# Rescheduling the hand-over from the last retention supers to the first batch's second layer norm, shared expert and weight splits across PE, ACT, DVE and Pool

A Trainium2 kernel in raw Bass, reviewed for correctness before it was run.

## The reference

~~~python
import numpy as np
import jax
import jax.numpy as jnp
def _softmax(x, axis=-1):
    return jax.nn.softmax(x, axis=axis)
def _gelu(x):
    return jax.nn.gelu(x, approximate=True)
def _silu(x):
    return jax.nn.silu(x)
def _sigmoid(x):
    return jax.nn.sigmoid(x)
def _layernorm(x, axis=-1, eps=1e-05):
    m = jnp.mean(x, axis=axis, keepdims=True)
    v = jnp.var(x, axis=axis, keepdims=True)
    return (x - m) / jnp.sqrt(v + eps)
def _scatter_add(tgt, idx, src, axis=0):
    return tgt.at[idx].add(src)
def _segment_sum(src, seg, n):
    return jax.ops.segment_sum(src, seg, n)
kernel_name = 'mk_seq_preln_d1_jaxref_r4_61c83c'
def setup_inputs(seed: int=0):
    np.random.seed(seed)
    _w = jnp.asarray
    def _L0_attn_setup():
        import jax, jax.numpy as jnp
        import numpy as np
        D_MODEL = 256
        N_HEADS = 16
        D_HEAD = D_MODEL // N_HEADS
        B, T = (2, 512)
        EPS = 1e-05
        key = jax.random.key(seed)
        ks = jax.random.split(key, 5)
        s = 1.0 / np.sqrt(D_MODEL)
        return {'x': jax.random.normal(ks[0], (B, T, D_MODEL), dtype=jnp.float32), 'W_q': jax.random.normal(ks[1], (D_MODEL, D_MODEL), dtype=jnp.float32) * s, 'W_k': jax.random.normal(ks[2], (D_MODEL, D_MODEL), dtype=jnp.float32) * s, 'W_v': jax.random.normal(ks[3], (D_MODEL, D_MODEL), dtype=jnp.float32) * s, 'W_o': jax.random.normal(ks[4], (D_MODEL, D_MODEL), dtype=jnp.float32) * s, 'gn_weight': jnp.ones((D_MODEL,), dtype=jnp.float32), 'gn_bias': jnp.zeros((D_MODEL,), dtype=jnp.float32)}
    _L0_attn_in = _L0_attn_setup()
    def _L0_ffn_setup():
        import jax, jax.numpy as jnp
        import numpy as np
        E = 8
        TOPK = 2
        PRIME = 11
        HASH_OFF = 7919
        N_SHARED = 1
        key = jax.random.key(seed)
        ks = jax.random.split(key, 8)
        B, T, C, Hs, Hr = (4, 2048, 256, 512, 256)
        sc = lambda k, shape, fan: jax.random.normal(k, shape, jnp.float32) * fan ** (-0.5)
        return {'x': jax.random.normal(ks[0], (B, T, C), jnp.float32), 't_emb': jax.random.normal(ks[1], (B, C), jnp.float32), 'sw1': sc(ks[2], (C, Hs), C), 'sb1': jnp.zeros((Hs,), jnp.float32), 'sw3': sc(ks[3], (C, Hs), C), 'sb3': jnp.zeros((Hs,), jnp.float32), 'sw2': sc(ks[4], (Hs, C), Hs), 'sb2': jnp.zeros((C,), jnp.float32), 'w1': sc(ks[5], (E, C, Hr), C), 'b1': jnp.zeros((E, Hr), jnp.float32), 'w2': sc(ks[6], (E, Hr, C), Hr), 'b2': jnp.zeros((E, C), jnp.float32)}
    _L0_ffn_in = _L0_ffn_setup()
    _d = {'L0_attn_x': _L0_attn_in['x'], 'L0_attn_W_q': _L0_attn_in['W_q'], 'L0_attn_W_k': _L0_attn_in['W_k'], 'L0_attn_W_v': _L0_attn_in['W_v'], 'L0_attn_W_o': _L0_attn_in['W_o'], 'L0_attn_gn_weight': _L0_attn_in['gn_weight'], 'L0_attn_gn_bias': _L0_attn_in['gn_bias'], 'L0_ffn_t_emb': _L0_ffn_in['t_emb'], 'L0_ffn_sw1': _L0_ffn_in['sw1'], 'L0_ffn_sb1': _L0_ffn_in['sb1'], 'L0_ffn_sw3': _L0_ffn_in['sw3'], 'L0_ffn_sb3': _L0_ffn_in['sb3'], 'L0_ffn_sw2': _L0_ffn_in['sw2'], 'L0_ffn_sb2': _L0_ffn_in['sb2'], 'L0_ffn_w1': _L0_ffn_in['w1'], 'L0_ffn_b1': _L0_ffn_in['b1'], 'L0_ffn_w2': _L0_ffn_in['w2'], 'L0_ffn_b2': _L0_ffn_in['b2']}
    _x0 = _d['L0_attn_x']
    _d['L0_attn_x'] = jax.random.normal(jax.random.fold_in(jax.random.key(seed), 1), (4, 1024, 256), dtype=_x0.dtype)
    del _x0
    return _d
def reference(L0_attn_x, L0_attn_W_q, L0_attn_W_k, L0_attn_W_v, L0_attn_W_o, L0_attn_gn_weight, L0_attn_gn_bias, L0_ffn_t_emb, L0_ffn_sw1, L0_ffn_sb1, L0_ffn_sw3, L0_ffn_sb3, L0_ffn_sw2, L0_ffn_sb2, L0_ffn_w1, L0_ffn_b1, L0_ffn_w2, L0_ffn_b2):
    def _L0_attn_ref(x, W_q, W_k, W_v, W_o, gn_weight, gn_bias):
        import jax, jax.numpy as jnp
        import numpy as np
        D_MODEL = 256
        N_HEADS = 16
        D_HEAD = D_MODEL // N_HEADS
        B, T = (2, 512)
        EPS = 1e-05
        b, t, dm = x.shape
        h, dh = (N_HEADS, D_HEAD)
        gammas = 1.0 - 2.0 ** (-5.0 - jnp.arange(h, dtype=jnp.float32))
        q = (x @ W_q.T).reshape(b, t, h, dh)
        k = (x @ W_k.T).reshape(b, t, h, dh)
        v = (x @ W_v.T).reshape(b, t, h, dh)
        idx = jnp.arange(t)
        diff = idx[:, None] - idx[None, :]
        pow_ = jnp.maximum(diff, 0).astype(jnp.float32)
        decay = jnp.where(diff >= 0, gammas[:, None, None] ** pow_, 0.0)
        scale = jnp.sqrt(jnp.float32(dh))
        attn = jnp.einsum('bihd,bjhd->bhij', q, k) * decay[None] / scale
        y = jnp.einsum('bhij,bjhd->bihd', attn, v)
        mean = y.mean(axis=(1, 3), keepdims=True)
        var = y.var(axis=(1, 3), keepdims=True)
        yn = (y - mean) / jnp.sqrt(var + EPS)
        yn = yn.reshape(b, t, dm) * gn_weight + gn_bias
        return yn @ W_o.T
    def _L0_ffn_ref(x, t_emb, sw1, sb1, sw3, sb3, sw2, sb2, w1, b1, w2, b2):
        import jax, jax.numpy as jnp
        import numpy as np
        E = 8
        TOPK = 2
        PRIME = 11
        HASH_OFF = 7919
        N_SHARED = 1
        B, T, C = x.shape
        N = B * T
        xf = x.reshape(N, C)
        shared = jax.nn.silu(xf @ sw1 + sb1) * (xf @ sw3 + sb3) @ sw2 + sb2
        tok = jnp.arange(N)
        out = jnp.zeros((N, C), x.dtype)
        for k in range(TOPK):
            exp_ids = (tok * PRIME + k * HASH_OFF) % E
            sort_idx = jnp.argsort(exp_ids)
            xs = xf[sort_idx].reshape(E, N // E, C)
            h = jax.nn.gelu(jnp.einsum('enc,ech->enh', xs, w1) + b1[:, None, :], approximate=False)
            y = jnp.einsum('enh,ehc->enc', h, w2) + b2[:, None, :]
            out = out.at[sort_idx].add(y.reshape(N, C))
        out = out / TOPK
        return ((shared + out) / (N_SHARED + 1)).reshape(B, T, C)
    x = L0_attn_x
    x = x + _L0_attn_ref(_layernorm(x, axis=-1), L0_attn_W_q, L0_attn_W_k, L0_attn_W_v, L0_attn_W_o, L0_attn_gn_weight, L0_attn_gn_bias)
    x = x + _L0_ffn_ref(_layernorm(x, axis=-1), L0_ffn_t_emb, L0_ffn_sw1, L0_ffn_sb1, L0_ffn_sw3, L0_ffn_sb3, L0_ffn_sw2, L0_ffn_sb2, L0_ffn_w1, L0_ffn_b1, L0_ffn_w2, L0_ffn_b2)
    return x
_drawn_inputs = setup_inputs
def setup_inputs(seed=0):
    import zlib
    import numpy as np
    out = dict(_drawn_inputs(seed))
    spreads = {'L0_attn_gn_weight': (1.0, 0.2),
     'L0_attn_gn_bias': (0.0, 0.1),
     'L0_ffn_sb1': (0.0, 0.375),
     'L0_ffn_sb3': (0.0, 0.393),
     'L0_ffn_sb2': (0.0, 0.1),
     'L0_ffn_b1': (0.0, 0.503),
     'L0_ffn_b2': (0.0, 0.341)}
    factors = {}
    for name, (base, spread) in spreads.items():
        noise = np.random.default_rng([zlib.crc32(name.encode()), seed]).standard_normal(out[name].shape)
        drawn = base * np.exp(spread * noise) if base else spread * noise
        out[name] = jnp.asarray(drawn.astype(out[name].dtype))
    for name, factor in factors.items():
        out[name] = (out[name] * factor).astype(out[name].dtype)
    return out
~~~

## The kernel before

This version passed the check below.

Parts that the change does not touch are left out, as marked.

~~~python
from contextlib import ExitStack
import concourse.bass as bass
from concourse import mybir
F32 = mybir.dt.float32
F32R = mybir.dt.float32r
ALU = mybir.AluOpType
ACT = mybir.ActivationFunctionType
P = 128
NBATCH, T, D = 4, 1024, 256
CB = D // P
NH, DH = 16, 16
EPS = 1e-5
SUPER = 256
NSUP = T // SUPER
TILES = SUPER // P
CH = 64
CPS = SUPER // CH
CPB = T // CH
GROUPS = NH * DH // P
PAIRS = 4
NE = 8
HS, HR = 512, 256
MS, MR = HS // P, HR // P
HALF = T // 2
ORDER = [NE - 1] + list(range(NE - 1))
MASK_COLS = dict(ident=(0, P), blockmask=(P, 2 * P), headmean=(2 * P, 3 * P), causal=(3 * P, 3 * P + CH),
                  parity=(3 * P + CH, 3 * P + CH + 2))
MASK_W = 3 * P + CH + 2
class SplitWeight:
    def __init__(self, nc, ctx, name, shape, lo_first=False):
        if not lo_first:
            self.hi = ctx.enter_context(nc.sbuf_tensor(name + "_hi", shape, F32R))
        with nc.sbuf_tensor(name + "_raw", shape, F32) as self.raw:
            pass
        self.lo = ctx.enter_context(nc.sbuf_tensor(name + "_lo", shape, F32R))
        if lo_first:
            self.hi = ctx.enter_context(nc.sbuf_tensor(name + "_hi", shape, F32R))
    def flat(self, part, first=0, end=None):
        a = part[:, first:end]
        return a.rearrange("p a b -> p (a b)") if len(a.shape) == 3 else a.rearrange("p a b c -> p (a b c)")
def ahead(b, s, k):
    return b + (s + k) // NSUP, (s + k) % NSUP
def moe_retention(nc, xa, xs, wattn, gnw, gnb, sw1, sw3, sw2, w1, w2, sb1, sb3, b1, sb2, b2, decay, masks, out):
    x1_dram = nc.dram_tensor("x1_scratch", [NBATCH, P, NE * D], F32).ap()
    last = NBATCH - 1
    with ExitStack() as ctx:
        def sem(name):
            return ctx.enter_context(nc.semaphore(name))
        banks = [ctx.enter_context(nc.psum_tensor(f"bank{i}", [P, 512], F32)) for i in range(8)]
        p_bank, s_bank, y_bank = banks[0:2], banks[2], banks[3:5]
        a_bank, b_bank, c_bank = banks[5:8]
        last_out_bank = (c_bank, y_bank[0], y_bank[1], s_bank)
        h1_bank, h3_bank = (a_bank, p_bank[0]), (b_bank, p_bank[1])
        e_bank, o_bank = (*y_bank, a_bank, b_bank), (s_bank, c_bank)
        def sb(name, shape, dt=F32, stack=ctx):
            return stack.enter_context(nc.sbuf_tensor(name, shape, dt))
        sw1_split = SplitWeight(nc, ctx, "sw1", [P, CB, HS])
        sw3_split = SplitWeight(nc, ctx, "sw3", [P, CB, HS])
        wo_split = SplitWeight(nc, ctx, "wo", [P, 1, CB, D])
        msk = sb("msk", [P, MASK_W])
        gn_w = sb("gn_w", [P, GROUPS])
        gn_b = sb("gn_b", [P, GROUPS])
        minus_half = sb("minus_half", [P, 4])
# ... lines 64 to 122 left out
        w2_split = SplitWeight(nc, ctx, "w2", [P, NE, MR, D])
        ghi = [sb("ghi0", [P, MS, HALF], F32R), ghi1]
        glo = [sb("glo0", [P, MS, HALF], F32R), glo1]
        def const(name):
            return msk[:, slice(*MASK_COLS[name])]
        def by_chunks(a):
            return a[:].rearrange("p g (c j) -> p c g j", c=CPS)
        def t_bank(h):
            return p_bank[0] if isinstance(h, int) and h == 1 else a_bank
        def t2_bank(b, j):
            if isinstance(b, int) and b == 0:
                return (a_bank, b_bank, c_bank, c_bank)[j]
            return (a_bank, b_bank, p_bank[0], p_bank[1])[j]
        def expert_buffer(e):
            return 3 if e == NE - 1 else e % 3
        ident, blockmask, headmean, causal, parity = (const(n) for n in ("ident", "blockmask", "headmean", "causal", "parity"))
        wo_hi, wo_lo = wo_split.hi[:, 0], wo_split.lo[:, 0]
        x_landed = [sem(f"x_landed{i}") for i in range(NSUP)]
        w_landed = [sem(f"w{n}_landed") for n in "qkvo"]
        dec0_landed, dec_landed, msk_landed, gn_landed = (sem(n) for n in ("dec0_landed", "dec_landed", "msk_landed", "gn_landed"))
        xres_landed, x1_stored = sem("xres_landed"), sem("x1_stored")
        whi_ready, wlo_ready, cleared, half_set = (sem(n) for n in ("whi_ready", "wlo_ready", "cleared", "half_set"))
# ... lines 145 to 174 left out
        def _(sp):
# ... lines 176 to 188 left out
            for dst, src in ((s1b, sb1), (s3b, sb3), (r1b, b1)):
                sp.dma_start(dst[:], src).then_inc(c2_landed, 16)
            sp.dma_start(slot_bias[:], b2.partition_broadcast(P)).then_inc(bias_landed, 16)
            sp.dma_start(sbias[:], sb2.partition_broadcast(P)).then_inc(bias_landed, 16)
# ... lines 193 to 201 left out
            def store(b):
                for half in range(2):
                    sp.wait_ge(o_ready, b * NE + 4 * (half + 1))
                    at = slice(4 * half, 4 * half + 4)
                    sp.dma_start(out[b].rearrange("p (s d) -> p s d", s=NE)[:, at, :], xr[:, at, :]).then_inc(stored, 16)
# ... lines 207 to 235 left out
        def _(pe):
# ... lines 237 to 301 left out
            def retain(b, s, c):
# ... lines 303 to 315 left out
                for g in range(GROUPS):
                    for p in range(PAIRS):
                        mm = nc.tensor.matmul(y_bank[c % 2][32 * p:32 * p + 32, g * CH:(g + 1) * CH],
                                              vexp[s % 2][:, c, g * PAIRS + p, :], pm[c % 2][:, g * PAIRS + p, :],
                                              start=(m == 0 and g == 0), stop=True, skip_group_check=True)
                mm.then_inc(y_done, 1)
                if m == CPB - 1:
                    return
# ... lines 324 to 326 left out
                for g in range(GROUPS):
                    mm = nc.tensor.matmul(s_bank[:, g * P:(g + 1) * P], ktok[s % 2][lo:lo + CH, t, g, :],
                                          vtok[s % 2][lo:lo + CH, t, g, :], start=(m == 0 and g == 0), stop=True,
                                          skip_group_check=True)
                mm.then_inc(s_done, 1)
            def head_means(b):
                pe.wait_ge(kT_ready, (b + 1) * NSUP if isinstance(b, int) and b == last else b * NSUP + (NSUP + 2))
                pe.wait_ge(gn_aggr, b + 1)
                nc.tensor.matmul(c_bank[:, 0:GROUPS], headmean, y_mv[:, :, 0], start=True, stop=True).then_inc(gn_mean, 1)
            def head_vars(b):
                pe.wait_ge(gn_e, b + 1)
                nc.tensor.matmul(c_bank[:, 8:8 + GROUPS], headmean, y_e[:], start=True, stop=True).then_inc(gn_var, 1)
            def output(b, j, bank):
                if j == 0:
# ... lines 341 to 343 left out
                for i in range(2):
                    at = (2 * j + i) * P
                    w = [(yhi[:, c, at:at + P], ylo[:, c, at:at + P]) for c in range(CB)]
                    mm = split_product(bank[:, i * D:(i + 1) * D], w, [(wo_hi[:, c, :], wo_lo[:, c, :]) for c in range(CB)])
                mm.then_inc(o_done, 1)
            def step(b, s, norm=False, out=False):
                static = isinstance(b, int)
# ... lines 351 to 354 left out
                for c in range(CPS):
# ... lines 356 to 363 left out
                    retain(b, s, c)
                    if c == 1 and more[2]:
                        transpose_x(*ahead(b, s, 2))
                    if norm and c == 0:
                        head_means(b - 1)
                    if norm and c == 1:
                        head_vars(b - 1)
                    if out and c < 2:
                        output(b - 1, c, c_bank)
                    if not more[1]:
                        if c == 0:
                            for j in range(3):
                                transpose_x2(0, j)
                        if c == 2:
                            transpose_x2(0, 3)
                            pe.wait_ge(c2_landed, 48)
                            pe.wait_ge(sw13_lo, 2)
                            shared(0, 0)
                if out:
                    pe.wait_ge(x1_ready, b * 4)
            def transpose_x2(b, j):
                half, c = j // CB, j % CB
                if isinstance(b, int) and b == 0:
                    if j == 3:
                        pe.wait_ge(x2lo_ready, 3)
                elif j == 0:
                    pe.wait_ge(gelu_ready, b * NE)
                if c == 0:
                    pe.wait_ge(xn2_ready, b * 2 + (half + 1))
                for t in range(4):
                    mm = nc.tensor.transpose(t2_bank(b, j)[:, t * P:(t + 1) * P],
                                             xl[:, 4 * half + t, c * P:(c + 1) * P], ident)
                mm.then_inc(t2_done, 1)
            def shared(b, i):
                half, m = i // MS, i % MS
                if i == 0:
                    pe.wait_ge(x2lo_ready, b * 4 + 2)
                elif i == 1:
                    pe.wait_ge(x2lo_ready, b * 4 + 4)
                x = [(x2hi[:, c, half * HALF:(half + 1) * HALF], x2lo[:, c, half * HALF:(half + 1) * HALF]) for c in range(CB)]
                for w13, bank, done, read in ((sw1_split, h1_bank, h1_done, sil_ready), (sw3_split, h3_bank, h3_done, gf_ready)):
# ... lines 405 to 408 left out
            def expert(b, q):
# ... lines 410 to 416 left out
                for m in range(MR):
                    w = [(w1_split.hi[:, e, c, m * P:(m + 1) * P], w1_split.lo[:, e, c, m * P:(m + 1) * P]) for c in range(CB)]
                    mm = split_product(e_bank[q % 4][:, m * 2 * P:(m + 1) * 2 * P], w, x)
                mm.then_inc(e_done, 1)
            def slot(b, s):
                if s in (0, 4):
# ... lines 423 to 454 left out
            step(0, 0)
            step(0, 1)
            with pe.Fori(0, NBATCH - 1) as b:
                step(b, 2)
                step(b, 3)
                step(b + 1, 0, norm=True)
                step(b + 1, 1, out=True)
            step(NBATCH - 1, 2)
            step(NBATCH - 1, 3)
            pe.wait_ge(x2lo_ready, 4)
            head_means(last)
            shared(0, 1)
            head_vars(last)
            for i in range(2, MS + 1):
                shared(0, i)
            for j in range(4):
                output(last, j, last_out_bank[j])
            for i in range(MS + 1, 2 * MS):
                shared(0, i)
            pe.wait_ge(x1_ready, NBATCH * 4)
            pe.wait_ge(w1_lo, 4)
            pe.wait_ge(w2_lo, 3)
            with pe.Fori(0, last) as b:
# ... lines 478 to 482 left out
        def _(act):
            def high_x(b, s):
                h = b * NSUP + s
                act.wait_ge(t_done, h + 1)
                nc.scalar.activation(xhi[:].rearrange("p c t -> p (c t)"), t_bank(h)[:], ACT.Copy).then_inc(xhi_ready, 1)
            def copy_v(b, s):
                h = b * NSUP + s
# ... lines 490 to 498 left out
            def copy_k(b, s):
                h = b * NSUP + s
                act.wait_ge(kt_done, h + 1)
                nc.scalar.activation(ktok[s % 2][:].rearrange("p t g n -> p (t g n)"), b_bank[:], ACT.Copy).then_inc(ktok_copied, 1)
            def spread_q(b, s):
                h = b * NSUP + s
                act.wait_ge(qT_ready, h + 1)
                for p in range(PAIRS):
                    at = slice(32 * p, 32 * p + 32)
                    cp = nc.scalar.activation(qexp_hi[s % 2][at, :, :, p, :], qT[s % 2][at].rearrange("p g (c i) -> p c g i", c=CPS),
                                              ACT.Copy)
                cp.then_inc(qexp_hi_ready, 1)
            def copy_y(b, s, c):
                n = (b * NSUP + s) * CPS + c
# ... lines 513 to 516 left out
                nc.scalar.activation(dst,
                                     y_bank[c % 2][:, 0:GROUPS * CH].rearrange("p (g i) -> p g i", g=GROUPS),
                                     ACT.Copy).then_inc(y_copied, 1)
            def normalise_y(b):
                act.wait_ge(gn_ready, b + 1)
                act.wait_ge(y0_moved, b + 1)
                for g in range(GROUPS):
                    nc.scalar.activation(yn[:, g, :].rearrange("p (s k u) -> p s k u", s=NE, k=CPB),
                                         yT[:, g, :].rearrange("p (k s u) -> p s k u", s=NE, k=CPB),
                                         ACT.Identity, bias=y_b[:, g:g + 1], scale=y_a[:, g:g + 1]).then_inc(yn_ready, 1)
            def high_y(b, g):
                act.wait_ge(yn_ready, b * GROUPS + (g + 1))
                nc.scalar.activation(yhi[:, g, :], yn[:, g, :], ACT.Copy).then_inc(yhi_ready, 1)
            def step(b, s, norm=False, out=False):
                static = isinstance(b, int)
                g = b * NSUP + s
                more = [not (static and g + k >= NBATCH * NSUP) for k in range(3)]
                if more[1]:
                    spread_q(*ahead(b, s, 1))
                    copy_v(*ahead(b, s, 1))
                copy_y(b, s, 0)
                if not more[1]:
                    high_x2(0, 0)
                copy_y(b, s, 1)
                if more[2]:
                    high_x(*ahead(b, s, 2))
                if not more[1]:
                    high_x2(0, 1)
                    high_x2(0, 2)
                copy_y(b, s, 2)
                if more[1]:
                    copy_k(*ahead(b, s, 1))
                else:
                    high_x2(0, 3)
                    silu(0, 0)
                copy_y(b, s, 3)
                if norm:
                    normalise_y(b - 1)
                    for g in range(GROUPS):
                        high_y(b - 1, g)
                if not more[1]:
                    high_w1(0)
                    high_w1(1)
            def high_w1(part):
                if part == 0:
                    act.wait_ge(w1_landed, 16)
                es = slice(part * NE // 2, (part + 1) * NE // 2)
                nc.scalar.activation(w1_split.hi[:, es], w1_split.raw[:, es], ACT.Copy).then_inc(w1_hi, 1)
            def high_w2(part):
                if part == 0:
                    act.wait_ge(w2_landed, 16)
                es = slice(part * NE // 2, (part + 1) * NE // 2)
                nc.scalar.activation(w2_split.hi[:, es], w2_split.raw[:, es], ACT.Copy, scale=0.25).then_inc(w2_hi, 1)
            def high_x2(b, j):
                half, c = j // CB, j % CB
                act.wait_ge(t2_done, b * 4 + (j + 1))
                cp = nc.scalar.activation(x2hi[:, c, half * HALF:(half + 1) * HALF], t2_bank(b, j)[:], ACT.Copy)
                if half == 0:
                    cp = nc.scalar.activation(x2hi[:, c, T:T + P], t2_bank(b, j)[:, 0:P], ACT.Copy)
                cp.then_inc(x2hi_ready, 1)
            def silu(b, i):
                m = i % MS
                act.wait_ge(h1_done, b * 8 + (i + 1))
                if i >= 2:
                    act.wait_ge(gf_ready, b * 8 + (i - 1))
                nc.scalar.activation(sil[i % 2][:], h1_bank[i % 2][:], ACT.Silu, bias=s1b[:, m:m + 1]).then_inc(sil_ready, 1)
            def high_gate(b, i):
                act.wait_ge(gf_ready, b * 8 + (i + 1))
                nc.scalar.activation(ghi[i // MS][:, i % MS, :], gf[i % 3][:], ACT.Copy).then_inc(ghi_ready, 1)
            def experts(b, more):
                for q in range(NE):
# ... lines 588 to 597 left out
                    act.wait_ge(gelu_ready, b * NE + (q + 1))
                    nc.scalar.activation(ehi[expert_buffer(e)][:], hf[q % 2][:], ACT.Copy).then_inc(ehi_ready, 1)
                    if q == 1:
                        high_gate(b, 2 * MS - 1)
# ... lines 602 to 606 left out
            for i in range(3):
                act.wait_ge(w_landed[i], 16)
                nc.scalar.activation(wqkv_split.hi[:, i], wqkv_split.raw[:, i], ACT.Copy).then_inc(whi_ready, 1)
                if i == 1:
                    high_x(0, 0)
# ... lines 612 to 617 left out
            act.wait_ge(w_landed[3], 16)
            nc.scalar.activation(wo_hi, wo_split.raw[:, 0], ACT.Copy).then_inc(whi_ready, 1)
            step(0, 0)
            act.wait_ge(sw13_landed, 32)
            for w in (sw1_split, sw3_split):
                nc.scalar.activation(w.hi[:], w.raw[:], ACT.Copy).then_inc(sw13_hi, 1)
            step(0, 1)
            with act.Fori(0, NBATCH - 1) as b:
                step(b, 2)
                step(b, 3)
                step(b + 1, 0, norm=True)
                step(b + 1, 1, out=True)
            step(NBATCH - 1, 2)
            step(NBATCH - 1, 3)
            silu(0, 1)
            normalise_y(last)
            silu(0, 2)
            high_gate(0, 0)
            high_y(last, 0)
            silu(0, 3)
            high_y(last, 1)
            high_gate(0, 1)
            silu(0, 4)
            high_gate(0, 2)
            high_gate(0, 3)
            act.wait_ge(sw2_landed, 16)
            nc.scalar.activation(sw2_split.hi[:], sw2_split.raw[:], ACT.Copy, scale=0.5).then_inc(sw2_hi, 1)
            high_w2(0)
            high_w2(1)
            for i in range(5, 8):
                silu(0, i)
                high_gate(0, i - 1)
            act.wait_ge(x1_stored, NBATCH * 16)
# ... lines 651 to 658 left out
        def _(dve):
# ... lines 660 to 674 left out
            def ln_apply(b, s):
# ... lines 676 to 680 left out
                ts.then_inc(xn_ready, 1)
            def spread_k_hi(b, s):
                h = b * NSUP + s
                dve.wait_ge(kT_ready, h + 1)
# ... lines 685 to 687 left out
            def spread_k_lo(b, s, odd):
# ... lines 689 to 693 left out
                if odd:
                    tt.then_inc(keo_ready, 1)
            def low_x(b, s):
                h = b * NSUP + s
                dve.wait_ge(xhi_ready, h + 1)
                nc.vector.tensor_tensor(xlo[:].rearrange("p c t -> p (c t)"), t_bank(h)[:],
                                        xhi[:].rearrange("p c t -> p (c t)").bitcast(F32), ALU.subtract).then_inc(xlo_ready, 1)
            def decay_qk(b, s, i):
                h = b * NSUP + s
                dst, bank, done, ready = ((qT, b_bank, q_done, qT_ready), (kT, c_bank, k_done, kT_ready))[i]
                dve.wait_ge(done, h + 1)
                nc.vector.tensor_tensor(dst[s % 2][:], bank[:].rearrange("p (g t) -> p g t", g=GROUPS),
                                        dec[:, i, :, s * SUPER:(s + 1) * SUPER], ALU.mult).then_inc(ready, 1)
            def mask_scores(b, s, c):
                n = (b * NSUP + s) * CPS + c
                dve.wait_ge(sc_done, n + 1)
# ... lines 710 to 728 left out
            def gn_spread(b):
                dve.wait_ge(gn_mean, b + 1)
                nc.vector.tensor_copy(y_mh[:], c_bank[:, 0:GROUPS])
                nc.vector.tensor_tensor(y_d[:], c_bank[:, 0:GROUPS], y_mv[:, :, 0], ALU.subtract).then_inc(gn_dev, 1)
                dve.wait_ge(gn_dev, b + 1)
                nc.vector.tensor_tensor(y_dd[:], y_d[:], y_d[:], ALU.mult).then_inc(gn_sq, 1)
                dve.wait_ge(gn_sq, b + 1)
                nc.vector.tensor_tensor(y_e[:], y_dd[:], y_mv[:, :, 1], ALU.add).then_inc(gn_e, 1)
            def gn_eps(b):
                dve.wait_ge(gn_var, b + 1)
                nc.vector.tensor_scalar(y_ve[:], c_bank[:, 8:8 + GROUPS], EPS, None, ALU.add).then_inc(gn_ve, 1)
            def gn_affine(b):
                dve.wait_ge(gn_rstd, b + 1)
                nc.vector.tensor_tensor(y_a[:], y_r[:], gn_w[:], ALU.mult).then_inc(gn_a, 1)
                dve.wait_ge(gn_a, b + 1)
                nc.vector.tensor_tensor(y_ma[:], y_mh[:], y_a[:], ALU.mult).then_inc(gn_ma, 1)
                dve.wait_ge(gn_ma, b + 1)
                nc.vector.tensor_tensor(y_b[:], gn_b[:], y_ma[:], ALU.subtract).then_inc(gn_ready, 1)
            def low_y(b, g):
                dve.wait_ge(yhi_ready, b * GROUPS + (g + 1))
                nc.vector.tensor_tensor(ylo[:, g, :], yn[:, g, :], yhi[:, g, :].bitcast(F32), ALU.subtract).then_inc(ylo_ready, 1)
            def residual(b, j, bank):
                if j == 0:
                    dve.wait_ge(xres_landed, (b + 1) * 16)
                dve.wait_ge(o_done, b * 4 + (j + 1))
                part = xres[:, 2 * j:2 * j + 2, :].rearrange("p s d -> p (s d)")
                nc.vector.tensor_tensor(part, bank[:], part, ALU.add).then_inc(x1_ready, 1)
            def step(b, s, norm=False, out=False):
                static = isinstance(b, int)
                g = b * NSUP + s
                more = [not (static and g + k >= NBATCH * NSUP) for k in range(3)]
                early = more[1] and not more[2]
                if not (static and g == 0):
                    y_sums(*ahead(b - 1, s, 3))
                if norm:
                    gn_channels(b - 1)
                if more[2]:
                    ln_sums(*ahead(b, s, 2))
                if more[1]:
                    decay_qk(*ahead(b, s, 1), 0)
                    decay_qk(*ahead(b, s, 1), 1)
                if more[2]:
                    ln_apply(*ahead(b, s, 2))
                if early:
                    ln2_sums(0, 0)
                if not more[1]:
                    ln2_apply(0, 1)
                mask_scores(b, s, 0)
                mask_scores(b, s, 1)
                if more[1]:
                    spread_k_hi(*ahead(b, s, 1))
                mask_state(b, s, 0)
                if out:
                    residual(b - 1, 0, c_bank)
                mask_scores(b, s, 2)
                if norm:
                    gn_spread(b - 1)
                if early:
                    ln2_apply(0, 0)
                if not more[1]:
                    low_x2(0, 0)
                mask_state(b, s, 1)
                if out:
                    residual(b - 1, 1, c_bank)
                mask_scores(b, s, 3)
                if norm:
                    gn_eps(b - 1)
                if out:
                    residual(b - 1, 2, c_bank)
                if more[2]:
                    low_x(*ahead(b, s, 2))
                if not more[1]:
                    low_x2(0, 1)
                    low_x2(0, 2)
                mask_state(b, s, 2)
                if more[1]:
                    spread_k_lo(*ahead(b, s, 1), 0)
                if norm:
                    gn_affine(b - 1)
                if out:
                    residual(b - 1, 3, c_bank)
                if not more[1]:
                    low_x2(0, 3)
                mask_state(b, s, 3)
                if more[1]:
                    spread_k_lo(*ahead(b, s, 1), 1)
                if early:
                    ln2_sums(0, 1)
                if not more[1]:
                    gate(0, 0)
            def ln2_sums(b, half):
                if half == 0:
                    dve.wait_ge(xl_landed, (b + 1) * 16)
                for t in range(4):
                    bs = nc.vector.bn_stats(ln2_st[:, t, :], xl[:, 4 * half + t, :])
                bs.then_inc(ln2_stats, 1)
                passed(ln2_stats, b * 2 + (half + 1))
                for t in range(4):
                    ag = nc.vector.bn_aggr(ln2_mv[:, t, :], ln2_st[:, t, :])
                ag.then_inc(ln2_aggr, 1)
                dve.wait_ge(ln2_aggr, b * 2 + (half + 1))
                nc.vector.tensor_scalar(ln2_ve[:], ln2_mv[:, :, 1], EPS, None, ALU.add).then_inc(ln2_var, 1)
            def ln2_apply(b, half):
                dve.wait_ge(ln2_rstd, b * 2 + (half + 1))
                for t in range(4):
                    ts = nc.vector.tensor_scalar(xl[:, 4 * half + t, :], xl[:, 4 * half + t, :], ln2_mv[:, t, 0:1], ln2_r[:, t:t + 1],
                                                 ALU.subtract, ALU.mult)
                ts.then_inc(xn2_ready, 1)
            def low_x2(b, j):
                half, c = j // CB, j % CB
                dve.wait_ge(x2hi_ready, b * 4 + (j + 1))
                at = slice(half * HALF, (half + 1) * HALF)
                tt = nc.vector.tensor_tensor(x2lo[:, c, at], t2_bank(b, j)[:], x2hi[:, c, at].bitcast(F32), ALU.subtract)
                if half == 0:
                    tt = nc.vector.tensor_tensor(x2lo[:, c, T:T + P], t2_bank(b, j)[:, 0:P], x2hi[:, c, T:T + P].bitcast(F32),
                                                 ALU.subtract)
                tt.then_inc(x2lo_ready, 1)
            def gate(b, i):
                m = i % MS
                if i >= 3:
                    dve.wait_ge(glo_ready, b * 8 + (i - 2))
                dve.wait_ge(h3_done, b * 8 + (i + 1))
                dve.wait_ge(sil_ready, b * 8 + (i + 1))
                nc.vector.scalar_tensor_tensor(gf[i % 3][:], h3_bank[i % 2][:], s3b[:, m:m + 1], sil[i % 2][:],
                                               ALU.add, ALU.mult).then_inc(gf_ready, 1)
            def low_gate(b, i):
                half, m = i // MS, i % MS
                dve.wait_ge(ghi_ready, b * 8 + (i + 1))
                nc.vector.tensor_tensor(glo[half][:, m, :], gf[i % 3][:], ghi[half][:, m, :].bitcast(F32),
                                        ALU.subtract).then_inc(glo_ready, 1)
            def low_expert(b, q):
                k = expert_buffer(ORDER[q])
                dve.wait_ge(ehi_ready, b * NE + (q + 1))
                nc.vector.tensor_tensor(elo[k][:], hf[q % 2][:], ehi[k][:].bitcast(F32), ALU.subtract).then_inc(elo_ready, 1)
            def add_slot(b, s):
                if s == 0:
# ... lines 865 to 883 left out
            def low_w2(w, hi_done, scale, first, end):
                dve.wait_ge(*hi_done)
                nc.vector.scalar_tensor_tensor(w.flat(w.lo, first, end), w.flat(w.raw, first, end), scale,
                                               w.flat(w.hi, first, end).bitcast(F32), ALU.mult, ALU.subtract).then_inc(w2_lo, 1)
            for i in range(2):
                nc.vector.memset(vexp[i][:], 0.0).then_inc(cleared, 1)
# ... lines 890 to 892 left out
            def low_w(i):
                w, j = (wqkv_split, i) if i < 3 else (wo_split, 0)
                lo, raw, hi = w.lo[:, j], w.raw[:, j], w.hi[:, j]
                dve.wait_ge(whi_ready, i + 1)
                nc.vector.tensor_tensor(lo, raw, hi.bitcast(F32), ALU.subtract).then_inc(wlo_ready, 1)
            low_w(0)
            ln_apply(0, 1)
# ... lines 900 to 916 left out
                step(b, 2)
                step(b, 3)
                step(b + 1, 0, norm=True)
                step(b + 1, 1, out=True)
            step(NBATCH - 1, 2)
            step(NBATCH - 1, 3)
            y_sums(last, NSUP - 1)
            gn_channels(last)
            gn_spread(last)
            gate(0, 1)
            gn_eps(last)
            gn_affine(last)
            low_gate(0, 0)
            low_y(last, 0)
            gate(0, 2)
            low_y(last, 1)
            low_gate(0, 1)
            gate(0, 3)
            low_gate(0, 2)
            low_gate(0, 3)
            gate(0, 4)
            low_w2(sw2_split, (sw2_hi, 1), 0.5, 0, MS)
            residual(last, 0, last_out_bank[0])
            residual(last, 1, last_out_bank[1])
            low_w2(w2_split, (w2_hi, 1), 0.25, 0, NE // 2)
# ... lines 942 to 955 left out
        def _(pool):
# ... lines 957 to 959 left out
            def ln_power(b, s):
                pool.wait_ge(ln_var, b * NSUP + (s + 1))
                nc.gpsimd.tensor_tensor(ln_r[:], ln_ve[:], minus_half[:, 0:TILES], ALU.pow).then_inc(ln_rstd, 1)
            def gn_power(b):
                pool.wait_ge(gn_ve, b + 1)
                nc.gpsimd.tensor_tensor(y_r[:], y_ve[:], minus_half[:, 0:GROUPS], ALU.pow).then_inc(gn_rstd, 1)
            def move_y0(b):
# ... lines 967 to 969 left out
                nc.gpsimd.tensor_copy(yT[:, :, 0:SUPER], y0[:]).then_inc(y0_moved, 1)
            def low_y(b, g):
                passed(yhi_ready, b * GROUPS + (g + 1))
                nc.gpsimd.tensor_tensor(ylo[:, g, :], yn[:, g, :], yhi[:, g, :].bitcast(F32), ALU.subtract).then_inc(ylo_ready, 1)
            def spread_q_low(b, s):
                h = b * NSUP + s
                passed(qexp_hi_ready, h + 1)
                for p in range(PAIRS):
                    if p:
                        pool.wait_ge(qexp_lo_ready, h * PAIRS + p)
                    at = slice(32 * p, 32 * p + 32)
                    nc.gpsimd.tensor_tensor(qexp_lo[s % 2][at, :, :, p, :], by_chunks(qT[s % 2])[at],
                                            qexp_hi[s % 2][at, :, :, p, :].bitcast(F32), ALU.subtract).then_inc(qexp_lo_ready, 1)
                passed(qexp_lo_ready, (h + 1) * PAIRS)
            def step(b, s, norm=False, out=False):
                static = isinstance(b, int)
                g = b * NSUP + s
                if out:
                    low_y(b - 1, 0)
                if not (static and g + 2 >= NBATCH * NSUP):
                    ln_power(*ahead(b, s, 2))
                if out:
                    low_y(b - 1, 1)
                if not (static and g + 1 >= NBATCH * NSUP):
                    spread_q_low(*ahead(b, s, 1))
                if norm:
                    gn_power(b - 1)
                if s == 1:
                    move_y0(b)
            def ln2_power(b, half):
                pool.wait_ge(ln2_var, b * 2 + (half + 1))
                nc.gpsimd.tensor_tensor(ln2_r[:], ln2_ve[:], minus_half[:], ALU.pow).then_inc(ln2_rstd, 1)
            def experts(b, more):
                pool.wait_ge(xr_landed, (b + 1) * 16)
                nc.gpsimd.tensor_tensor(xr[:], xr[:], slot_bias[:], ALU.add).then_inc(biased, 1)
                if more:
                    ln2_power(b + 1, 0)
                    ln2_power(b + 1, 1)
            def low_w(w, hi_ready, count, first, end, done):
                passed(hi_ready, count)
                nc.gpsimd.tensor_tensor(w.flat(w.lo, first, end), w.flat(w.raw, first, end),
                                        w.flat(w.hi, first, end).bitcast(F32), ALU.subtract).then_inc(done, 1)
            def slot_bias_sums():
                pool.wait_ge(bias_landed, 32)
                nc.gpsimd.tensor_scalar(sbias[:], sbias[:], 0.5, None, ALU.mult)
                nc.gpsimd.tensor_copy(bias7[:], slot_bias[:, NE - 1, :]).then_inc(bias_part, 1)
                for i, s in enumerate(reversed(range(NE))):
                    pool.wait_ge(bias_part, i + 1)
                    before = slot_bias[:, s - 1, :] if s else bias7[:]
                    nc.gpsimd.tensor_tensor(slot_bias[:, s, :], slot_bias[:, s, :], before, ALU.add).then_inc(bias_part, 1)
            def slot_bias_means():
                passed(bias_part, NE + 1)
                nc.gpsimd.tensor_scalar(slot_bias[:], slot_bias[:], 0.25, None, ALU.mult).then_inc(bias_part, 1)
                pool.wait_ge(bias_part, NE + 2)
                nc.gpsimd.tensor_tensor(slot_bias[:], slot_bias[:], sbias[:].unsqueeze(1).broadcast_to([P, NE, D]),
                                        ALU.add).then_inc(bias_ready, 1)
            nc.gpsimd.memset(minus_half[:], -0.5).then_inc(half_set, 1)
            pool.wait_ge(half_set, 1)
            def clear_q(i):
                for q in (qexp_hi[i], qexp_lo[i]):
# ... lines 1030 to 1037 left out
            for i, w in enumerate((sw1_split, sw3_split)):
                low_w(w, sw13_hi, i + 1, 0, CB, sw13_lo)
            with pool.Fori(0, NBATCH - 1) as b:
                step(b, 2)
                step(b, 3)
                step(b + 1, 0, norm=True)
                step(b + 1, 1, out=True)
            step(NBATCH - 1, 2)
            step(NBATCH - 1, 3)
            ln2_power(0, 0)
            ln2_power(0, 1)
            slot_bias_sums()
            for part in range(4):
                if part == 2:
                    gn_power(last)
                low_w(w1_split, w1_hi, part // 2 + 1, part * NE // 4, (part + 1) * NE // 4, w1_lo)
            slot_bias_means()
            pool.wait_ge(bias_ready, 1)
            with pool.Fori(0, last) as b:
                experts(b, True)
            experts(last, False)
def constants():
    import numpy as np
    residue = np.array([3 * s % NE for s in range(NE)])
    time = (np.arange(CH // NE)[None, :] * NE + residue[:, None]).reshape(-1)
    t = (np.arange(CPB)[:, None] * CH + time[None, :]).reshape(-1).astype(np.float64)
# ... lines 1064 to 1071 left out
    masks[:, slice(*MASK_COLS["causal"])] = np.tile(time[None, :] >= time[:, None], (2, 1))
    masks[:, slice(*MASK_COLS["parity"])] = (np.arange(P)[:, None] // DH % 2) == np.arange(2)[None, :]
    return decay, masks, residue
def kernel(**inputs):
# ... lines 1076 to 1106 left out
    args = {k: nc.dram_tensor(k, v.shape, mybir.dt.from_np(v.dtype), kind="ExternalInput").ap() for k, v in arrays.items()}
    out = nc.dram_tensor("out", [NBATCH, P, NE * D], F32, kind="ExternalOutput").ap()
# ... lines 1109 to 1113 left out
~~~

## The change

The change reorders work around the last two retention steps so that retention keeps the engines and less of the feed-forward start sits inside it. Only the first two normalised-x transposes stay in the last step. The other two move behind it and use the two score banks, so one fixed tuple `t2_bank` serves every batch. The first half's layer-norm statistics and power run earlier in step (3,2). In every step `ln_apply` and `spread_k_hi` move behind score masks, and the slot-bias work becomes one Pool function again.

~~~diff
--- before.py
+++ after.py
@@ -50,8 +50,9 @@
         p_bank, s_bank, y_bank = banks[0:2], banks[2], banks[3:5]
         a_bank, b_bank, c_bank = banks[5:8]
         last_out_bank = (c_bank, y_bank[0], y_bank[1], s_bank)
         h1_bank, h3_bank = (a_bank, p_bank[0]), (b_bank, p_bank[1])
+        t2_bank = (a_bank, b_bank, p_bank[0], p_bank[1])
         e_bank, o_bank = (*y_bank, a_bank, b_bank), (s_bank, c_bank)
         def sb(name, shape, dt=F32, stack=ctx):
             return stack.enter_context(nc.sbuf_tensor(name, shape, dt))
         sw1_split = SplitWeight(nc, ctx, "sw1", [P, CB, HS])
@@ -128,12 +129,8 @@
         def by_chunks(a):
             return a[:].rearrange("p g (c j) -> p c g j", c=CPS)
         def t_bank(h):
             return p_bank[0] if isinstance(h, int) and h == 1 else a_bank
-        def t2_bank(b, j):
-            if isinstance(b, int) and b == 0:
-                return (a_bank, b_bank, c_bank, c_bank)[j]
-            return (a_bank, b_bank, p_bank[0], p_bank[1])[j]
         def expert_buffer(e):
             return 3 if e == NE - 1 else e % 3
         ident, blockmask, headmean, causal, parity = (const(n) for n in ("ident", "blockmask", "headmean", "causal", "parity"))
         wo_hi, wo_lo = wo_split.hi[:, 0], wo_split.lo[:, 0]
@@ -369,30 +366,21 @@
                     if norm and c == 1:
                         head_vars(b - 1)
                     if out and c < 2:
                         output(b - 1, c, c_bank)
-                    if not more[1]:
-                        if c == 0:
-                            for j in range(3):
-                                transpose_x2(0, j)
-                        if c == 2:
-                            transpose_x2(0, 3)
-                            pe.wait_ge(c2_landed, 48)
-                            pe.wait_ge(sw13_lo, 2)
-                            shared(0, 0)
+                    if c == 0 and not more[1]:
+                        transpose_x2(0, 0)
+                        transpose_x2(0, 1)
                 if out:
                     pe.wait_ge(x1_ready, b * 4)
             def transpose_x2(b, j):
                 half, c = j // CB, j % CB
-                if isinstance(b, int) and b == 0:
-                    if j == 3:
-                        pe.wait_ge(x2lo_ready, 3)
-                elif j == 0:
+                if j == 0 and not (isinstance(b, int) and b == 0):
                     pe.wait_ge(gelu_ready, b * NE)
                 if c == 0:
                     pe.wait_ge(xn2_ready, b * 2 + (half + 1))
                 for t in range(4):
-                    mm = nc.tensor.transpose(t2_bank(b, j)[:, t * P:(t + 1) * P],
+                    mm = nc.tensor.transpose(t2_bank[j][:, t * P:(t + 1) * P],
                                              xl[:, 4 * half + t, c * P:(c + 1) * P], ident)
                 mm.then_inc(t2_done, 1)
             def shared(b, i):
                 half, m = i // MS, i % MS
@@ -460,13 +448,16 @@
                 step(b + 1, 0, norm=True)
                 step(b + 1, 1, out=True)
             step(NBATCH - 1, 2)
             step(NBATCH - 1, 3)
-            pe.wait_ge(x2lo_ready, 4)
+            transpose_x2(0, 2)
+            transpose_x2(0, 3)
             head_means(last)
-            shared(0, 1)
+            pe.wait_ge(c2_landed, 48)
+            pe.wait_ge(sw13_lo, 2)
+            shared(0, 0)
             head_vars(last)
-            for i in range(2, MS + 1):
+            for i in range(1, MS + 1):
                 shared(0, i)
             for j in range(4):
                 output(last, j, last_out_bank[j])
             for i in range(MS + 1, 2 * MS):
@@ -534,30 +525,22 @@
                 if more[1]:
                     spread_q(*ahead(b, s, 1))
                     copy_v(*ahead(b, s, 1))
                 copy_y(b, s, 0)
-                if not more[1]:
-                    high_x2(0, 0)
                 copy_y(b, s, 1)
                 if more[2]:
                     high_x(*ahead(b, s, 2))
                 if not more[1]:
+                    high_x2(0, 0)
                     high_x2(0, 1)
-                    high_x2(0, 2)
                 copy_y(b, s, 2)
                 if more[1]:
                     copy_k(*ahead(b, s, 1))
-                else:
-                    high_x2(0, 3)
-                    silu(0, 0)
                 copy_y(b, s, 3)
                 if norm:
                     normalise_y(b - 1)
                     for g in range(GROUPS):
                         high_y(b - 1, g)
-                if not more[1]:
-                    high_w1(0)
-                    high_w1(1)
             def high_w1(part):
                 if part == 0:
                     act.wait_ge(w1_landed, 16)
                 es = slice(part * NE // 2, (part + 1) * NE // 2)
@@ -569,11 +552,11 @@
                 nc.scalar.activation(w2_split.hi[:, es], w2_split.raw[:, es], ACT.Copy, scale=0.25).then_inc(w2_hi, 1)
             def high_x2(b, j):
                 half, c = j // CB, j % CB
                 act.wait_ge(t2_done, b * 4 + (j + 1))
-                cp = nc.scalar.activation(x2hi[:, c, half * HALF:(half + 1) * HALF], t2_bank(b, j)[:], ACT.Copy)
+                cp = nc.scalar.activation(x2hi[:, c, half * HALF:(half + 1) * HALF], t2_bank[j][:], ACT.Copy)
                 if half == 0:
-                    cp = nc.scalar.activation(x2hi[:, c, T:T + P], t2_bank(b, j)[:, 0:P], ACT.Copy)
+                    cp = nc.scalar.activation(x2hi[:, c, T:T + P], t2_bank[j][:, 0:P], ACT.Copy)
                 cp.then_inc(x2hi_ready, 1)
             def silu(b, i):
                 m = i % MS
                 act.wait_ge(h1_done, b * 8 + (i + 1))
@@ -628,18 +611,23 @@
                 step(b + 1, 0, norm=True)
                 step(b + 1, 1, out=True)
             step(NBATCH - 1, 2)
             step(NBATCH - 1, 3)
+            high_x2(0, 2)
+            high_x2(0, 3)
+            silu(0, 0)
+            high_w1(0)
+            normalise_y(last)
             silu(0, 1)
-            normalise_y(last)
+            high_y(last, 0)
             silu(0, 2)
             high_gate(0, 0)
-            high_y(last, 0)
-            silu(0, 3)
             high_y(last, 1)
             high_gate(0, 1)
+            silu(0, 3)
+            high_gate(0, 2)
             silu(0, 4)
-            high_gate(0, 2)
+            high_w1(1)
             high_gate(0, 3)
             act.wait_ge(sw2_landed, 16)
             nc.scalar.activation(sw2_split.hi[:], sw2_split.raw[:], ACT.Copy, scale=0.5).then_inc(sw2_hi, 1)
             high_w2(0)
@@ -763,31 +751,27 @@
                 if norm:
                     gn_channels(b - 1)
                 if more[2]:
                     ln_sums(*ahead(b, s, 2))
+                if early:
+                    ln2_sums(0, 0)
                 if more[1]:
                     decay_qk(*ahead(b, s, 1), 0)
                     decay_qk(*ahead(b, s, 1), 1)
+                if early:
+                    ln2_apply(0, 0)
+                mask_scores(b, s, 0)
                 if more[2]:
                     ln_apply(*ahead(b, s, 2))
-                if early:
-                    ln2_sums(0, 0)
-                if not more[1]:
-                    ln2_apply(0, 1)
-                mask_scores(b, s, 0)
                 mask_scores(b, s, 1)
-                if more[1]:
-                    spread_k_hi(*ahead(b, s, 1))
                 mask_state(b, s, 0)
                 if out:
                     residual(b - 1, 0, c_bank)
                 mask_scores(b, s, 2)
+                if more[1]:
+                    spread_k_hi(*ahead(b, s, 1))
                 if norm:
                     gn_spread(b - 1)
-                if early:
-                    ln2_apply(0, 0)
-                if not more[1]:
-                    low_x2(0, 0)
                 mask_state(b, s, 1)
                 if out:
                     residual(b - 1, 1, c_bank)
                 mask_scores(b, s, 3)
@@ -797,26 +781,24 @@
                     residual(b - 1, 2, c_bank)
                 if more[2]:
                     low_x(*ahead(b, s, 2))
                 if not more[1]:
-                    low_x2(0, 1)
-                    low_x2(0, 2)
+                    ln2_apply(0, 1)
                 mask_state(b, s, 2)
                 if more[1]:
                     spread_k_lo(*ahead(b, s, 1), 0)
                 if norm:
                     gn_affine(b - 1)
                 if out:
                     residual(b - 1, 3, c_bank)
                 if not more[1]:
-                    low_x2(0, 3)
+                    low_x2(0, 0)
+                    low_x2(0, 1)
                 mask_state(b, s, 3)
                 if more[1]:
                     spread_k_lo(*ahead(b, s, 1), 1)
                 if early:
                     ln2_sums(0, 1)
-                if not more[1]:
-                    gate(0, 0)
             def ln2_sums(b, half):
                 if half == 0:
                     dve.wait_ge(xl_landed, (b + 1) * 16)
                 for t in range(4):
@@ -837,11 +819,11 @@
             def low_x2(b, j):
                 half, c = j // CB, j % CB
                 dve.wait_ge(x2hi_ready, b * 4 + (j + 1))
                 at = slice(half * HALF, (half + 1) * HALF)
-                tt = nc.vector.tensor_tensor(x2lo[:, c, at], t2_bank(b, j)[:], x2hi[:, c, at].bitcast(F32), ALU.subtract)
+                tt = nc.vector.tensor_tensor(x2lo[:, c, at], t2_bank[j][:], x2hi[:, c, at].bitcast(F32), ALU.subtract)
                 if half == 0:
-                    tt = nc.vector.tensor_tensor(x2lo[:, c, T:T + P], t2_bank(b, j)[:, 0:P], x2hi[:, c, T:T + P].bitcast(F32),
+                    tt = nc.vector.tensor_tensor(x2lo[:, c, T:T + P], t2_bank[j][:, 0:P], x2hi[:, c, T:T + P].bitcast(F32),
                                                  ALU.subtract)
                 tt.then_inc(x2lo_ready, 1)
             def gate(b, i):
                 m = i % MS
@@ -922,14 +904,17 @@
             step(NBATCH - 1, 3)
             y_sums(last, NSUP - 1)
             gn_channels(last)
             gn_spread(last)
+            low_x2(0, 2)
+            low_x2(0, 3)
+            gn_eps(last)
+            gate(0, 0)
+            gn_affine(last)
             gate(0, 1)
-            gn_eps(last)
-            gn_affine(last)
-            low_gate(0, 0)
             low_y(last, 0)
             gate(0, 2)
+            low_gate(0, 0)
             low_y(last, 1)
             low_gate(0, 1)
             gate(0, 3)
             low_gate(0, 2)
@@ -983,14 +968,15 @@
                 passed(qexp_lo_ready, (h + 1) * PAIRS)
             def step(b, s, norm=False, out=False):
                 static = isinstance(b, int)
                 g = b * NSUP + s
-                if out:
-                    low_y(b - 1, 0)
                 if not (static and g + 2 >= NBATCH * NSUP):
                     ln_power(*ahead(b, s, 2))
                 if out:
+                    low_y(b - 1, 0)
                     low_y(b - 1, 1)
+                if static and g + 2 == NBATCH * NSUP:
+                    ln2_power(0, 0)
                 if not (static and g + 1 >= NBATCH * NSUP):
                     spread_q_low(*ahead(b, s, 1))
                 if norm:
                     gn_power(b - 1)
@@ -1008,17 +994,16 @@
             def low_w(w, hi_ready, count, first, end, done):
                 passed(hi_ready, count)
                 nc.gpsimd.tensor_tensor(w.flat(w.lo, first, end), w.flat(w.raw, first, end),
                                         w.flat(w.hi, first, end).bitcast(F32), ALU.subtract).then_inc(done, 1)
-            def slot_bias_sums():
+            def slot_biases():
                 pool.wait_ge(bias_landed, 32)
                 nc.gpsimd.tensor_scalar(sbias[:], sbias[:], 0.5, None, ALU.mult)
                 nc.gpsimd.tensor_copy(bias7[:], slot_bias[:, NE - 1, :]).then_inc(bias_part, 1)
                 for i, s in enumerate(reversed(range(NE))):
                     pool.wait_ge(bias_part, i + 1)
                     before = slot_bias[:, s - 1, :] if s else bias7[:]
                     nc.gpsimd.tensor_tensor(slot_bias[:, s, :], slot_bias[:, s, :], before, ALU.add).then_inc(bias_part, 1)
-            def slot_bias_means():
                 passed(bias_part, NE + 1)
                 nc.gpsimd.tensor_scalar(slot_bias[:], slot_bias[:], 0.25, None, ALU.mult).then_inc(bias_part, 1)
                 pool.wait_ge(bias_part, NE + 2)
                 nc.gpsimd.tensor_tensor(slot_bias[:], slot_bias[:], sbias[:].unsqueeze(1).broadcast_to([P, NE, D]),
@@ -1043,16 +1028,13 @@
                 step(b + 1, 0, norm=True)
                 step(b + 1, 1, out=True)
             step(NBATCH - 1, 2)
             step(NBATCH - 1, 3)
-            ln2_power(0, 0)
             ln2_power(0, 1)
-            slot_bias_sums()
+            slot_biases()
+            gn_power(last)
             for part in range(4):
-                if part == 2:
-                    gn_power(last)
                 low_w(w1_split, w1_hi, part // 2 + 1, part * NE // 4, (part + 1) * NE // 4, w1_lo)
-            slot_bias_means()
             pool.wait_ge(bias_ready, 1)
             with pool.Fori(0, last) as b:
                 experts(b, True)
             experts(last, False)
~~~

## The check

The check is the build for the chip, then a run in the instruction-level simulator with its race detector on. The run must end, and the outputs must be finite and agree with the reference within bounds. The ways it can end:

A. it passes
B. a data race: two accesses to the same memory (SBUF, PSUM or DRAM) that nothing orders, a PSUM bank conflict among them
C. a semaphore race: a wait that different increments can meet, or an increment or clear that is not ordered with a wait and can change what the wait sees
D. deadlock or hang: instructions wait on each other for ever, whether the build finds the cycle, the simulator stops, or the run times out
E. NaN or inf turns up in an output or on the way
F. wrong values: finite, but they differ from the reference by more than the check allows
G. a read of memory that was never written or still holds another tile's data, or an access out of bounds
H. the build refuses the kernel: no space, an operand or instruction that the hardware rules do not allow, or a check of the builder such as low-precision accumulation
I. the chip stops the program with an error

## The review, before the run

**PSUM banks of the x2 transposes (highest risk).** Transposes 0 and 1 write `a_bank` and `b_bank` at the same point as before, after `retain(3,3,0)`. Transposes 2 and 3 now write `p_bank[0]` and `p_bank[1]` after step (3,3).
- The last readers of the score banks are `mask_scores(3,3,2)` and `mask_scores(3,3,3)`. `retain(3,3,2)` and `retain(3,3,3)` consume their `pm`. `transpose_x2(0,2)` also waits for `xn2_ready` 2, which `ln2_apply(0,1)` raises after `mask_scores(3,3,3)` in DVE order.
- `shared(0,0)` reuses a/b behind `x2lo_ready` 2. `shared(0,1)` reuses the p banks behind `x2lo_ready` 4. Each `low_x2` follows its `high_x2`, so both readers are finished.
- `c_bank` no longer holds transposes, so dropping `pe.wait_ge(x2lo_ready, 4)` before `head_means(last)` is sound. The `kT_ready` 16 wait covers the last reader of k.

**Layer-norm small buffers.**
- `ln2_ve`: `ln2_sums(0,1)` rewrites it after `ln2_apply(0,0)` has waited for `ln2_rstd` 1, so Pool has read it.
- `ln2_r`: Pool's second power waits for `ln2_var` 2, which follows `ln2_apply(0,0)` on DVE.
- `xl`: PE reads the first half while DVE writes the second, and these are disjoint.

**Deadlock, step (3,2).** DVE runs `ln2_sums(0,0)`, then the two decays, then waits for `ln2_rstd` 1. Pool runs `ln2_power(0,0)` before `spread_q_low(3,3)` and needs only `ln2_var` 1, so there is no cycle. With g=14 the condition `g + 2 == NBATCH * NSUP` holds exactly once.

**Deadlock, tail.**
- PE: t2 2 and 3, `head_means`, `shared(0,0)`, `head_vars`, `shared(0,1..4)`, outputs.
- DVE: `gn_spread` needs only `gn_mean`. `low_x2(0,2)` and `low_x2(0,3)` need ACT's copies, which are first after its step. `gn_eps` needs `head_vars`, behind `shared(0,0)`, which needs `x2lo_ready` 2, `c2_landed` and `sw13_lo`. `gate(0,0)` needs `silu(0,0)`.
- `gn_affine` needs Pool's `gn_power`, now ahead of the w1 splits. ACT's `normalise_y(last)` then proceeds, followed by `silu(0,1)` and `gate(0,1)`.
- `low_gate(0,0)` behind `gate(0,2)` is safe because `gf` has three buffers. `gate(0,3)` waits for `glo_ready` 1.
- `silu(0,3)` needs `gf_ready` 2 and `high_gate(0,3)` needs 4. Both are met in order.
- `high_w1(1)` stands behind `silu(0,4)`. Pool's third w1 part waits for it, and by then nothing ACT or DVE needs in the tail remains behind Pool.

**Loop steps.**
- `ln_apply` still precedes `mask_scores(.,1)`, while PE's `transpose_x` comes after `retain(.,1)`.
- `spread_k_hi` still precedes both `spread_k_lo` calls.
- Pool's `ln_power` ahead of both `low_y` calls waits only for `ln_var`, raised early in the DVE step. `low_y` still precedes `move_y0`, so the `y0_moved` wait still protects `yn`.

**Counts.** `t2_done`, `x2hi_ready`, `x2lo_ready`: 4 in the first batch. `ln2_rstd`: 2. `bias_part`: 1+8 meets `NE + 1`, then 10 meets `NE + 2`. `w1_hi` 2, `w1_lo` 4, `w2_lo` 3. `ghi_ready` and `yhi_ready` keep their order.

**Aliased SBUF.** Writes to `x2hi`, `x2lo`, `sil`, `gf` and `w1_split.hi` all move later or keep their place relative to retention, so lifetimes only relax. `bias_ready` no longer implies the w1 split, but PE waits for `w1_lo` 4 itself.

**Numerics, shapes.** The arithmetic and operands are the same. All three users of `t2_bank` shown now index the tuple.

**Least trust.** `ln2_sums(0,0)` now waits for `xl_landed` before `decay_qk(3,3)`. If the unseen SP code held that load for the last decay, DVE would lock. The load needs batch 0's stored x1, finished long before, so this looks unlikely. A hidden SP wait used as a proxy for a moved event is the other residue.

Chances: A 0.86, B 0.05, C 0.01, D 0.05, E 0.005, F 0.01, G 0.005, H 0.005, I 0.005.
Forecast: A.

## The result

The version passed the check.

## An earlier try

An earlier version of this change read memory that it had not written, or went out of bounds:

~~~text
RuntimeError: Attempt to read data for sbuf tensor glo0 (id: 111) accessed memory that's potentially conflicting with
  - pm1 (line 57, 
~~~

From that version to this one:

~~~diff
--- before.py
+++ after.py
@@ -751,30 +751,30 @@
                 if norm:
                     gn_channels(b - 1)
                 if more[2]:
                     ln_sums(*ahead(b, s, 2))
                 if early:
                     ln2_sums(0, 0)
                 if more[1]:
                     decay_qk(*ahead(b, s, 1), 0)
                     decay_qk(*ahead(b, s, 1), 1)
-                if more[2]:
-                    ln_apply(*ahead(b, s, 2))
                 if early:
                     ln2_apply(0, 0)
                 mask_scores(b, s, 0)
+                if more[2]:
+                    ln_apply(*ahead(b, s, 2))
                 mask_scores(b, s, 1)
-                if more[1]:
-                    spread_k_hi(*ahead(b, s, 1))
                 mask_state(b, s, 0)
                 if out:
                     residual(b - 1, 0, c_bank)
                 mask_scores(b, s, 2)
+                if more[1]:
+                    spread_k_hi(*ahead(b, s, 1))
                 if norm:
                     gn_spread(b - 1)
                 mask_state(b, s, 1)
                 if out:
                     residual(b - 1, 1, c_bank)
                 mask_scores(b, s, 3)
                 if norm:
                     gn_eps(b - 1)
                 if out:
@@ -907,18 +907,19 @@
             gn_spread(last)
             low_x2(0, 2)
             low_x2(0, 3)
             gn_eps(last)
             gate(0, 0)
             gn_affine(last)
             gate(0, 1)
             low_y(last, 0)
             gate(0, 2)
+            low_gate(0, 0)
             low_y(last, 1)
             low_gate(0, 1)
             gate(0, 3)
             low_gate(0, 2)
             low_gate(0, 3)
             gate(0, 4)
             low_w2(sw2_split, (sw2_hi, 1), 0.5, 0, MS)
             residual(last, 0, last_out_bank[0])
             residual(last, 1, last_out_bank[1])
@@ -962,23 +963,22 @@
                     if p:
                         pool.wait_ge(qexp_lo_ready, h * PAIRS + p)
                     at = slice(32 * p, 32 * p + 32)
                     nc.gpsimd.tensor_tensor(qexp_lo[s % 2][at, :, :, p, :], by_chunks(qT[s % 2])[at],
                                             qexp_hi[s % 2][at, :, :, p, :].bitcast(F32), ALU.subtract).then_inc(qexp_lo_ready, 1)
                 passed(qexp_lo_ready, (h + 1) * PAIRS)
             def step(b, s, norm=False, out=False):
                 static = isinstance(b, int)
                 g = b * NSUP + s
-                if out:
-                    low_y(b - 1, 0)
                 if not (static and g + 2 >= NBATCH * NSUP):
                     ln_power(*ahead(b, s, 2))
                 if out:
+                    low_y(b - 1, 0)
                     low_y(b - 1, 1)
                 if static and g + 2 == NBATCH * NSUP:
                     ln2_power(0, 0)
                 if not (static and g + 1 >= NBATCH * NSUP):
                     spread_q_low(*ahead(b, s, 1))
                 if norm:
                     gn_power(b - 1)
                 if s == 1:
                     move_y0(b)
~~~

## Why

**What the runs decide.** This version passed. The earlier try stopped on a read of `glo0` whose bytes conflict with `pm1`. Among the differences between the two, only the line `low_gate(0, 0)` touches `glo0`, since `low_gate` writes `glo[half][:, m, :]` and `glo[0]` is `glo0`. The try had dropped that call altogether, so block 0 of `glo0` was never written and kept the bytes of `pm1`. The other pieces that differ (`ln_apply`, `spread_k_hi`, Pool's `low_y`) stood in their old places in the try and moved only in this version; they do not touch `glo0`. No run restores the call alone.

**Why no wait caught the omission.** In the try, `gate(0, 3)` still found its `glo_ready` of 1, raised by `low_gate(0, 1)`. `gate(0, 4)` needs 2 and found 3, from low gates 1, 2 and 3. A semaphore counts calls and does not know which block was written. In this version low gates 0 to 3 each appear once before `gate(0, 4)`.

**`gf` with the later `low_gate(0, 0)`.** The call now follows `gate(0, 2)`. `gf` is indexed `i % 3`, so `gate(0, 3)` is the first to reuse slot 0, and `low_gate(0, 0)` precedes it in DVE order.

**`glo0` over `pm1`.** `low_gate(0, 0)` waits for `ghi_ready` 1. That needs `gf_ready` 1, which needs `h3_done` 1. PE raises `h3_done` in `shared(0, 0)`, after step (3,3) and so after the last `retain`. The write cannot reach `pm1` early.

**Banks of transposes 2 and 3.** They write `p_bank[0]` and `p_bank[1]` behind `pe.wait_ge(xn2_ready, b * 2 + (half + 1))`, here 2. `ln2_apply(0, 1)` gives that value after `mask_scores(b, s, 3)` in DVE order. Had `ln2_apply(0, 1)` stayed ahead of the masks, this wait would no longer cover the last mask read, and `retain`'s use of `pm` would have to stand in for it (not run). That the scores live in `p_bank` is inferred, since those lines are left out.

**`c_bank`.** The old wait for `x2lo_ready` 4 before `head_means(last)` guarded transposes in `c_bank`. None is there now, so its removal opens nothing.

**First-half layer norm.** In step (3,2) DVE runs `ln2_sums(0, 0)`, both decays, then `ln2_apply(0, 0)`, which waits for `ln2_rstd` 1. Pool's `ln2_power(0, 0)` runs where `g + 2 == NBATCH * NSUP`, that is g = 14, and needs only `ln2_var` 1, already raised. `ln2_sums(0, 1)` overwrites `ln2_mv` and `ln2_ve` at the end of that step. Put ahead of `ln2_apply(0, 0)`, it would replace the first half's means (not run).

**Order in the tail.**
- On ACT, `normalise_y(last)` stands ahead of `silu(0, 1)`. On DVE, `gn_affine(last)` stands ahead of `gate(0, 1)`. Were `gate(0, 1)` first, DVE would wait for a silu that ACT holds behind `normalise_y`, which waits for `gn_ready` from the later `gn_affine` (not run).
- On Pool, `gn_power(last)` stands ahead of the w1 loop. Behind that loop, Pool would wait for the second `w1_hi`. ACT raises it in `high_w1(1)`, after `normalise_y`, which needs Pool's power (not run).
- On PE, `head_means(last)` precedes `shared(0, 0)`, and `head_vars` follows it. The waits shown for `shared(0, 0)` itself are `x2lo_ready` 2, `c2_landed` and `sw13_lo`; part of `shared` is left out.

**The load behind `ln2_sums(0, 0)`.** It waits for `xl_landed` before the decays of (3,3). The pass shows that this load does not depend on those decays.

**Not settled.** The PE reads of `glo0`, the SBUF layout, SP's order and several bank waits lie in left-out lines. No run shows whether the schedule is faster.

## On a chip

The pass does not show how these orderings behave under real engine timing. The Trainium skill's page "PSUM — Partial Sum Buffer" says that two engines on one bank and quadrant at once raise an error on a chip and that colliding reads mostly return wrong data, so the `xn2_ready`, `x2hi_ready` and `x2lo_ready` waits in the code must also hold there. Nothing shown reports a chip run or a time.

## The review in hindsight

The forecast was right. The steps that decided it were the tail traced engine by engine (`gn_affine`, `normalise_y(last)`, `silu(0,1)`, `gate(0,1)`, with `gn_power` "now ahead of the w1 splits") and the order of `mask_scores(3,3,3)` before `ln2_apply(0,1)` for the p banks. It also placed the line that the earlier try lacked: "`low_gate(0,0)` behind `gate(0,2)` is safe because `gf` has three buffers."

There are two real gaps. The paragraph "Counts" gives no figure for `glo_ready` and does not list low gates 0 to 3. That list is the check that separates this version from the earlier try, because the waits shown accept three calls there.

"so lifetimes only relax" covers only buffers whose writes move later. `ln2_sums(0, 0)`, `ln2_power(0, 0)` and `ln2_apply(0, 0)` write `ln2_st`, `ln2_mv`, `ln2_ve`, `ln2_r` and `xl` earlier than before. Their bytes needed a look of their own, and the pass closed that question rather than the argument.

## What to carry to other kernels

When calls are moved by hand across a long schedule, list every call per index before and after, and check that each block of each buffer is still written. A counting semaphore can be satisfied by the neighbours of a dropped call, as `glo_ready` was in the earlier try. Where buffers share memory with earlier tensors, the missing write may first show up in the simulator at the read, as a conflict with the old owner.
